# A change to a kernel

A Trainium2 kernel in raw Bass. Each change is traced through the code before it is run; then its result is given, and at the end why.

## The inputs

The reference program's inputs, by name, type and shape:

~~~text
x: float32 [6250, 64]
src: int32 [200000]
dst: int32 [200000]
edge_attr_64: float32 [200000, 64]
L0_gnn_Wl: float32 [64, 64]
L0_gnn_Wr: float32 [64, 64]
L0_gnn_att: float32 [1, 4, 16]
L0_gnn_W1: float32 [64, 128]
L0_gnn_b1: float32 [64]
L0_gnn_W2: float32 [64, 64]
L0_gnn_b2: float32 [64]
L1_gnn_W1: float32 [64, 128]
L1_gnn_b1: float32 [128]
L1_gnn_W2: float32 [128, 64]
L1_gnn_b2: float32 [64]
L1_gnn_bn_gamma: float32 [64]
L1_gnn_bn_beta: float32 [64]
~~~

## The kernel

This version passes the check below. Parts that the changes do not touch are left out, as marked.

~~~python
from contextlib import ExitStack
import numpy as np
import concourse.bass as bass
from concourse import mybir
F32 = mybir.dt.float32
BF16 = mybir.dt.bfloat16
I32 = mybir.dt.int32
ALU = mybir.AluOpType
ACT = mybir.ActivationFunctionType
AX = mybir.AxisListType
P = 128
N, E, D = 6250, 200000, 64
HEADS = 4
DH = D // HEADS
SLOPE = 0.2
LN_EPS = 1e-5
BN_EPS = 1e-5
BLOCKS = -(-N // P)
LAST = N - (BLOCKS - 1) * P
EDGE_TILES = 8
EDGE_GROUP = EDGE_TILES * P
EDGE_GROUPS = -(-E // EDGE_GROUP)
FULL_EDGES = (EDGE_GROUPS - 1) * EDGE_GROUP
TAIL_PARTS = (E - FULL_EDGES) // EDGE_TILES
EDGE_COLS = EDGE_GROUPS * EDGE_TILES
FULL_COLS = EDGE_COLS - EDGE_TILES
GROUP_TILES = 4
GROUP = GROUP_TILES * P
LOG_P, LOG_ROW = 7, 12
ROW = 1 << LOG_ROW
SORT_LOG = LOG_P + LOG_ROW
NODE_BITS = 13
NODE_MASK = (1 << NODE_BITS) - 1
KEY_BIT = 1 << (2 * NODE_BITS + 1)
NO_KEY = float(np.array([KEY_BIT | ((1 << 2 * NODE_BITS) - 1)], np.int32).view(np.float32)[0])
CHUNKS = 13
CHUNK_ROWS = 32
GROUPS = 832
assert GROUPS * GROUP >= 2 * E + BLOCKS * (GROUP - 1) and GROUPS * GROUP <= 1 << SORT_LOG
TILES = GROUPS * GROUP_TILES
CHUNK_GROUPS = GROUPS // CHUNKS
CHUNK_TILES = TILES // CHUNKS
ROW_TILES = CHUNK_TILES // CHUNK_ROWS
SCAN = ROW_TILES * P
STEP_GROUPS = 2
STEP_TILES = STEP_GROUPS * GROUP_TILES
STEP = STEP_TILES * P
STEPS = GROUPS // STEP_GROUPS
CHUNK_STEPS = STEPS // CHUNKS
GATHER_SLOTS = 8
LAG = 4
PAD = GATHER_SLOTS * STEP_TILES
SORTED_STEPS = (1 << SORT_LOG) // STEP
FAR = 8192.0
BIG = 1e30
ACCW = DH + 1
SHIFT = 16384
def at_least(eng, sem, value):
    if isinstance(value, int) and value <= 0:
        return
    eng.wait_ge(sem, value)
def load_blocks(eng, tile, dram, sem):
    full = (BLOCKS - 1) * P
    eng.dma_start(tile[:, 0:BLOCKS - 1, :], dram[0:full, :].rearrange("(b p) f -> p b f", p=P)).then_inc(sem, 16)
    eng.dma_start(tile[0:LAST, BLOCKS - 1, :], dram[full:N, :]).then_inc(sem, 16)
def store_blocks(eng, dram, tile, sem):
    full = (BLOCKS - 1) * P
    eng.dma_start(dram[0:full, :].rearrange("(b p) f -> p b f", p=P), tile[:, 0:BLOCKS - 1, :]).then_inc(sem, 16)
# ... lines 69 to 79 stand in the diff
    chain.link(nc_reduce(dve, m.mean[:, :], x[:, :, :]))
    chain.link(dve.tensor_scalar(m.mean[:, :], m.mean[:, :], 1.0 / D, None, ALU.mult))
    spread = m.mean[:, :].unsqueeze(2).to_broadcast([P, BLOCKS, D])
    chain.link(dve.tensor_tensor(h[:, :, :], x[:, :, :], spread, ALU.subtract))
    chain.link(dve.tensor_tensor(square[:, :, :], h[:, :, :], h[:, :, :], ALU.mult))
    chain.link(nc_reduce(dve, m.var[:, :], square[:, :, :]))
    dve.tensor_scalar(m.var[:, :], m.var[:, :], 1.0 / D, LN_EPS, ALU.mult, ALU.add).then_inc(s_var, 1)
    dve.wait_ge(s_std, turn)
    chain.link(dve.reciprocal(m.rstd[:, :], m.rstd[:, :]))
    chain.link(dve.tensor_tensor(m.mean[:, :], m.rstd[:, :], m.rstd[:, :], ALU.mult))
    chain.link(dve.tensor_tensor(m.mean[:, :], m.mean[:, :], m.var[:, :], ALU.mult))
    chain.link(dve.tensor_scalar(m.mean[:, :], m.mean[:, :], -0.5, 1.5, ALU.mult, ALU.add))
    chain.link(dve.tensor_tensor(m.rstd[:, :], m.rstd[:, :], m.mean[:, :], ALU.mult))
    spread = m.rstd[:, :].unsqueeze(2).to_broadcast([P, BLOCKS, D])
    return dve.scalar_tensor_tensor(h[:, :, :], h[:, :, :], 0.0, spread, ALU.max, ALU.mult)
def nc_reduce(dve, out, in_, op=ALU.add):
    return dve.tensor_reduce(out, in_, AX.X, op)
def build(nc, t, out, stop=None):
    with ExitStack() as whole:
        m = Memory()
        m.nc, m.t, m.out = nc, t, out
        def sb(name, shape, dt, ctx=whole):
            return ctx.enter_context(nc.sbuf_tensor(name, shape, dt))
        def sem(name):
            return whole.enter_context(nc.semaphore(name))
        m.sb, m.sem = sb, sem
        m.bank = [whole.enter_context(nc.psum_tensor(f"bank{i}", [P, 512], F32)) for i in range(8)]
        m.gr_table = nc.dram_tensor("gr_table", (N, D), F32).ap()
        m.h2_table = nc.dram_tensor("h2_table", (N, D), F32).ap()
        m.gl_table = nc.dram_tensor("gl_table", (BLOCKS, P, D), F32).ap()
        m.gr_rows = nc.dram_tensor("gr_rows", (STEPS, P, STEP_TILES * D), F32).ap()
        m.place_rows = nc.dram_tensor("place_rows", (SORTED_STEPS, STEP), BF16).ap()
        m.pen_rows = nc.dram_tensor("pen_rows", (SORTED_STEPS, SCAN), BF16).ap()
        m.h = sb("h_sb", [P, BLOCKS, D], F32)
        m.src = sb("src_sb", [P, EDGE_COLS], I32)
        m.dst = sb("dst_sb", [P, EDGE_COLS], I32)
        m.ident = sb("ident", [P, P], F32)
        m.ident_bf = sb("ident_bf", [P, P], BF16)
        m.ones = sb("ones", [P, P], F32)
        m.iota_row = sb("iota_row", [P, P], F32)
        m.iota_node = sb("iota_node", [P, BLOCKS], F32)
        m.att = sb("att_sb", [P, D], F32)
        m.w1t_out = sb("w1t_out", [D, D], F32)
        m.w1t_h = sb("w1t_h", [D, D], F32)
        m.b1_l0 = sb("b1_l0", [D, 1], F32)
        m.w2t = sb("w2t", [D, D], F32)
        m.b2_l0 = sb("b2_l0", [P, D], F32)
        m.w1_l1 = sb("w1_l1", [D, 2 * D], F32)
        m.b1_l1 = sb("b1_l1", [2 * D, 1], F32)
        m.w2_l1 = sb("w2_l1", [2 * D, D], F32)
        m.cols_l1 = sb("cols_l1", [D, 3], F32)
        m.mean = sb("mean", [P, BLOCKS], F32)
        m.var = sb("var", [P, BLOCKS], F32)
# ... lines 133 to 175 left out
    nc, t, sb, sem, bank = m.nc, m.t, m.sb, m.sem, m.bank
# ... lines 177 to 411 left out
def sort(m, ctx):
    nc, sb, sem, bank = m.nc, m.sb, m.sem, m.bank
    bits = sb("bits", [P, LOG_P], I32, ctx)
    sign = sb("sign", [P, LOG_P + 1], F32, ctx)
    turn = sb("turn", [P, LOG_P + 1], F32, ctx)
# ... lines 417 to 421 left out
    turns = 2 * LOG_P
# ... lines 423 to 426 left out
    with nc.Block() as block:
# ... lines 428 to 431 left out
        def _(dve):
# ... lines 433 to 456 left out
            c.link(dve.tensor_copy(turn[:, 0:1], sign[:, 0:1]))
            c.link(dve.tensor_tensor(turn[:, 1:LOG_P + 1], sign[:, 1:LOG_P + 1], sign[:, 0:LOG_P], ALU.mult))
# ... lines 459 to 462 left out
            c.link(dve.tensor_scalar(m.keys[at][:, :], m.keys[at][:, :], turn[:, 0:1], None, ALU.mult))
            within = [1 << i for i in reversed(range(LOG_ROW))]
            for stage in range(LOG_ROW, SORT_LOG + 1):
# ... lines 466 to 488 left out
                else:
                    passes(within[1:-split], at, 0, ROW)
                    at = (at + LOG_ROW - 1 - split) % 2
                    for half in range(2):
                        passes(within[-split:], at, half * HALF, HALF)
                        done = m.keys[(at + split) % 2][:, half * HALF:(half + 1) * HALF]
                        c.link(dve.tensor_scalar(done, done, turn[:, which + 1:which + 2], None, ALU.mult))
# ... lines 496 to 501 left out
        def _(pe):
            for n in range(turns):
# ... lines 504 to 512 left out
        def _(act):
            for n in range(turns):
# ... lines 515 to 518 left out
def decode(m, ctx, final):
    nc, sb, sem, bank = m.nc, m.sb, m.sem, m.bank
# ... lines 521 to 526 left out
    before = sb("before", [P, 1], F32, ctx)
# ... lines 528 to 539 left out
    with nc.Block() as block:
        @block.sync
        def _(sp):
            sp.wait_ge(s_seg, 1)
            sp.dma_start(before[1:P, :], seg[0:P - 1, ROW - 1:ROW]).then_inc(s_before, 16)
# ... lines 545 to 563 left out
        def _(dve):
            c = Chain(dve, s_chain)
            key = keys[:, :].bitcast(I32)
            c.link(dve.memset(before[:, :], -1.0))
# ... lines 568 to 577 left out
            c.link(dve.tensor_tensor(pad_f[:, 0:1], seg[:, 0:1], before[:, :], ALU.not_equal))
# ... lines 579 to 590 left out
def attention(m, ctx):
    nc, sb, sem, bank = m.nc, m.sb, m.sem, m.bank
    U = GATHER_SLOTS
    V = 4
    outer = CHUNK_STEPS // U
    SW = STEP_TILES * D
    PAIRS = STEP_TILES * HEADS
    rows = [sb(f"rows{k}", [P, STEP_TILES, D], F32, ctx) for k in range(U)]
    rows2 = [sb(f"rows_again{k}", [P, STEP_TILES, D], F32, ctx) for k in range(V)]
    stage = [sb(f"stage{k}", [P, STEP_TILES], I32, ctx) for k in range(U)]
    place_b = [sb(f"place_b{k}", [P, STEP], BF16, ctx) for k in range(V)]
    hot_t = [sb(f"hot_t{k}", [P, STEP], F32, ctx) for k in range(LAG)]
    gl_s = [sb(f"gl_step{k}", [P, STEP_GROUPS, D], F32, ctx) for k in range(U)]
    hot2 = [sb(f"hot_sum{k}", [P, STEP_TILES, P], BF16, ctx) for k in range(LAG)]
    fore = sb("fore", [P, SCAN], F32, ctx)
    z, leaky = (fore[:, i * SW:(i + 1) * SW].rearrange("p (g f) -> p g f", f=D) for i in range(2))
    wide = sb("wide", [P, SW + STEP_TILES * HEADS * ACCW], F32, ctx)
    top = wide[:, 0:SCAN]
    weighed = wide[:, 0:SW].rearrange("p (g f) -> p g f", f=D)
    rest = wide[:, SW:].rearrange("p (g w) -> p g w", g=STEP_TILES)
    terms = sb("terms", [P, PAIRS, ACCW], F32, ctx)
    parts = [sb(f"parts{k}", [P, STEP_TILES, 3, HEADS * ACCW], BF16, ctx) for k in range(LAG)]
    scores = sb("scores", [P, CHUNK_TILES, HEADS], F32, ctx)
    weights = sb("weights", [P, CHUNK_TILES, HEADS], F32, ctx)
    score_s = sb("score_s", [P, SCAN], F32, ctx)
    pen_s = sb("pen_s", [P, SCAN + 1], BF16, ctx)
    edge_cols = sb("edge_cols", [P, 4], F32, ctx)
    init = sb("init", [P, 2], F32, ctx)
    least = sb("least", [1, HEADS, CHUNK_ROWS + 1], F32, ctx)
    latest = sb("latest", [1, HEADS, CHUNK_ROWS + 1], F32, ctx)
    ahead = sb("ahead", [1, HEADS, CHUNK_ROWS + 1], F32, ctx)
    link = sb("link", [1, HEADS, CHUNK_ROWS], F32, ctx)
    back = sb("back", [1, HEADS, CHUNK_ROWS], F32, ctx)
    inits = sb("inits", [1, 2, P], F32, ctx)
    same = sb("same", [1, HEADS], F32, ctx)
    newer = sb("newer", [1, HEADS], F32, ctx)
    again = sb("again", [1, HEADS + 1], F32, ctx)
    again_all = sb("again_all", [P, HEADS + 1], F32, ctx)
    is_node = sb("is_node", [P, 1], F32, ctx)
    factor = sb("factor", [P, HEADS], F32, ctx)
    s_staged = sem("s_staged")
    s_pool = sem("s_pool")
    s_sp = sem("s_sp")
    s_gath = [sem(f"s_gath{k}") for k in range(U)]
    s_store = [sem(f"s_store{k}") for k in range(U)]
    s_load = [sem(f"s_load{k}") for k in range(V)]
    s_place = [sem(f"s_place{k}") for k in range(V)]
    s_gl = [sem(f"s_gl{k}") for k in range(U)]
    s_hot = sem("s_hot")
    s_hi, s_rest, s_mid, s_parts = sem("s_hi"), sem("s_rest"), sem("s_mid"), sem("s_parts")
    s_step = sem("s_step")
    s_z, s_leaky, s_weighed = sem("s_z"), sem("s_leaky"), sem("s_weighed")
    s_score = sem("s_score")
    s_dve_wait = sem("s_dve_wait")
    s_terms = sem("s_terms")
    s_acc = sem("s_acc")
    s_chain = sem("s_att_dve")
    s_pens = sem("s_pens")
    s_sorted = sem("s_sorted")
    s_scores_ps = sem("s_scores_ps")
    s_score_s = sem("s_score_s")
    s_edge, s_edge_ps = sem("s_edge"), sem("s_edge_ps")
    s_inits, s_inits_ps = sem("s_inits"), sem("s_inits_ps")
    s_again_arg, s_again = sem("s_again_arg"), sem("s_again")
# ... lines 655 to 678 stand in the diff
    def place_loads(j, k):
        return (j * (U // V) + k // V + 1) * 16
    with nc.Block() as block:
        @block.gpsimd
        def _(pool):
            def body(j):
                for k in range(U):
                    q = U * j + k
                    at_least(pool, s_store[k], j * 16)
                    at_least(pool, s_z, q - U + 1)
                    pool.wait_ge(s_staged, q + 1)
                    pool.sem_inc(s_pool, 1)
# ... lines 691 to 698 stand in the diff
            def load_place(q, slot):
                at_least(sp, s_hot, q - V + 1)
                sp.dma_start(place_b[slot][:, :], m.place_rows[bass.ds(q, 1), :].to_broadcast([P, STEP])
                             ).then_inc(s_place[slot], 16)
            def load_left(q, slot):
                for i in range(STEP_GROUPS):
                    blk = sp.value_load(m.blk_i[0:1, bass.ds(q * STEP_GROUPS + i, 1)], min_val=0, max_val=BLOCKS - 1)
                    sp.dma_start(gl_s[slot][:, i, :], m.gl_table[bass.ds(blk, 1), :, :].rearrange("b p f -> p (b f)")
                                 ).then_inc(s_gl[slot], 16)
            def body(part, j, first):
                for k in range(U):
                    q, r = U * j + k, U * j + k - CHUNK_STEPS
                    if part.sum:
                        at_least(sp, s_terms, r - V + 1)
                        sp.dma_start(rows2[k % V][:, :, :].rearrange("p g f -> p (g f)"),
                                     m.gr_rows[bass.ds(r, 1), :, :].rearrange("q p f -> p (q f)")
                                     ).then_inc(s_load[k % V], 16)
                    if part.score:
                        load_place(q + LAG + 2, (k + LAG + 2) % V)
                        load_left(q + LAG + 2, (k + LAG + 2) % U)
                        sp.wait_ge(s_gath[k], (j + 1) * 16 * STEP_TILES)
                        sp.dma_start(m.gr_rows[bass.ds(q, 1), :, :].rearrange("q p f -> p (q f)"),
                                     rows[k][:, :, :].rearrange("p g f -> p (g f)")).then_inc(s_store[k], 16)
            for q in range(LAG + 2):
# ... lines 723 to 734 stand in the diff
        @block.tensor
        def _(pe):
            def left(slot, loads):
                pe.wait_ge(s_gl[slot], loads * 16 * STEP_GROUPS)
                for g in range(STEP_TILES):
                    last = pe.matmul(bank[slot % LAG][:, g * D:(g + 1) * D], hot_t[slot % LAG][:, g * P:(g + 1) * P],
                                     gl_s[slot][:, g // GROUP_TILES, :], start=True, stop=True)
                return last
            def scatter(slot):
                for g in range(STEP_TILES):
                    last = pe.matmul(sums_of(slot, g // GROUP_TILES), hot2[slot][:, g, :],
                                     parts[slot][:, g, :, :].rearrange("p w f -> p (w f)"),
                                     start=g % GROUP_TILES == 0, stop=g % GROUP_TILES == GROUP_TILES - 1)
                return last
            def body(part, j, first):
                for k in range(U):
                    q = U * j + k
                    if part.sum:
                        pe.wait_ge(s_parts, q - CHUNK_STEPS + 1)
                    else:
                        pe.wait_ge(s_hot, q + LAG + 1)
                    if part.score:
                        last = left((k + LAG) % U, j + (k + LAG) // U + 1)
                    if part.sum:
                        last = scatter(k % LAG)
                    last.then_inc(s_step, 1)
            def scan(part):
                c = part.c
                pe.wait_ge(s_sorted, c + 1)
                if part.sum:
                    pe.wait_ge(s_acc, c * CHUNK_GROUPS)
                for g in range(ROW_TILES):
                    last = pe.transpose(bank[6 + g // HALF][:, g % HALF * P:(g % HALF + 1) * P], top[:, g * P:(g + 1) * P],
                                        m.ident[:, :])
                last.then_inc(s_scores_ps, 1)
                pe.wait_ge(s_score_s, 2 * (c + 1))
                pe.wait_ge(s_edge, c + 1)
                for v in range(4):
                    last = pe.transpose(bank[6][0:1, v * P:(v + 1) * P], edge_cols[:, v:v + 1], m.ident[:, :])
                last.then_inc(s_edge_ps, 1)
                if part.sum:
                    pe.wait_ge(s_again, c)
                    pe.wait_ge(s_inits, c + 1)
                    pe.matmul(bank[7][:, 2:3 + HEADS], m.ones[0:1, :], again[:, :], start=True, stop=True)
                else:
                    pe.wait_ge(s_inits, c + 1)
                for v in range(2):
                    last = pe.transpose(bank[7][:, v:v + 1], inits[0:1, v, :], m.ident[0:1, 0:1])
                last.then_inc(s_inits_ps, 1)
                pe.wait_ge(s_exp, c + 1)
                for g in range(ROW_TILES):
                    last = pe.transpose(bank[6 + g // HALF][:, g % HALF * P:(g % HALF + 1) * P],
                                        score_s[:, g * P:(g + 1) * P], m.ident[:, :])
                last.then_inc(s_back_ps, 1)
            for q in range(LAG):
# ... lines 790 to 799 stand in the diff
        @block.scalar
        def _(act):
            def load_pens(c):
                for h in range(HEADS):
                    act.dma_start(pen_s[h * CHUNK_ROWS:(h + 1) * CHUNK_ROWS, 0:SCAN],
                                  m.pen_rows[bass.ds(c * CHUNK_ROWS, CHUNK_ROWS), :]).then_inc(s_pens, 16)
            load_pens(0)
            def body(part, j, first):
                if not part.sum:
                    return
                for k in range(U):
                    r = U * j + k - CHUNK_STEPS
                    act.wait_ge(s_terms, r + 1)
                    nc.scalar.copy(parts[k % LAG][:, :, 0, :], terms_by_tile).then_inc(s_hi, 1)
                    act.wait_ge(s_rest, r + 1)
                    nc.scalar.copy(parts[k % LAG][:, :, 1, :], rest[:, :, :]).then_inc(s_mid, 1)
# ... lines 816 to 822 stand in the diff
                nc.scalar.copy(top[:, :].rearrange("p (g h r) -> p g h r", g=ROW_TILES, h=HEADS),
                               scores[:, :, :].rearrange("p (r g) h -> p g h r", g=ROW_TILES)
                               ).then_inc(s_sorted, 1)
                act.wait_ge(s_scores_ps, c + 1)
                nc.scalar.copy(score_s[:, 0:HALF * P], bank[6][:, :]).then_inc(s_score_s, 1)
                if part.sum:
                    act.wait_ge(s_again_arg, c)
# ... lines 830 to 842 stand in the diff
            att = m.att[:, :].unsqueeze(1).to_broadcast([P, STEP_TILES, D])
            places = m.iota_row[:, :].unsqueeze(1).to_broadcast([P, STEP_TILES, P])
            def hot_of(q, slot, place_slot, loads):
                dve.wait_ge(s_place[place_slot], loads)
                dve.tensor_scalar(hot_t[slot][:, :], place_b[place_slot][:, :], m.iota_node[:, 0:1], None, ALU.is_equal
                                  ).then_inc(s_hot, 1)
            def stage_of(k, q):
                return dve.tensor_scalar(stage[k][:, :], m.row_of[:, bass.ds(q * STEP_TILES, STEP_TILES)], 0.0, None,
                                         ALU.add)
            def accumulate(r, slot, i):
                blk = dve.value_load(m.blk_i[0:1, bass.ds(r * STEP_GROUPS + i, 1)], min_val=0, max_val=BLOCKS - 1)
                sums = m.acc[:, bass.ds(blk, 1), :, :].rearrange("p b w f -> p (b w f)")
                at_least(dve, s_acc, STEP_GROUPS * r + i)
                dve.tensor_tensor(sums, sums, sums_of(slot, i), ALU.add).then_inc(s_acc, 1)
            def body(part, j, first):
                for k in range(U):
# ... lines 859 to 867 stand in the diff
                        dve.tensor_tensor(z[:, :, :], bank[k % LAG][:, 0:SW].rearrange("p (g f) -> p g f", f=D),
                                          rows[k][:, :, :], ALU.add).then_inc(s_z, 1)
                    if part.sum:
                        weight = weights[:, bass.ds(tile, STEP_TILES), :].rearrange("p g h -> p (g h)")
                        dve.wait_ge(s_load[k % V], place_loads(j - outer, k))
                        dve.tensor_tensor(terms[:, :, 0:DH],
                                          rows2[k % V][:, :, :].rearrange("p g (h f) -> p (g h) f", f=DH),
                                          weight.unsqueeze(2).to_broadcast([P, PAIRS, DH]), ALU.mult)
                        dve.tensor_copy(terms[:, :, DH:ACCW], weight.unsqueeze(2)).then_inc(s_terms, 1)
                    if add:
                        accumulate(r - LAG, k % LAG, 0)
                    if part.score:
                        hot_of(q + LAG, k % LAG, (k + LAG) % V, place_loads(j, k + LAG))
                        dve.wait_ge(s_z, q + 1)
                        dve.scalar_tensor_tensor(leaky[:, :, :], z[:, :, :], SLOPE, z[:, :, :], ALU.mult,
                                                 ALU.max).then_inc(s_leaky, 1)
                    if add:
                        accumulate(r - LAG, k % LAG, 1)
                    if part.sum:
                        dve.wait_ge(s_hi, r + 1)
                        dve.tensor_tensor(rest[:, :, :], terms_by_tile, parts[k % LAG][:, :, 0, :], ALU.subtract
                                          ).then_inc(s_rest, 1)
                        at = m.place[:, bass.ds(r * STEP_TILES, STEP_TILES)].unsqueeze(2).to_broadcast([P, STEP_TILES, P])
                        dve.tensor_tensor(hot2[k % LAG][:, :, :], places, at, ALU.is_equal)
                    if part.score:
                        dve.wait_ge(s_leaky, q + 1)
                        dve.tensor_tensor(weighed[:, :, :], leaky[:, :, :], att, ALU.mult).then_inc(s_weighed, 1)
                        at_least(dve, s_gath[(k - 1) % U], (j + (k > 0)) * 16 * STEP_TILES)
                        stage_of((k - 1) % U, q + U - 1).then_inc(s_staged, 1)
                    if part.sum:
                        dve.wait_ge(s_mid, r + 1)
                        dve.tensor_tensor(parts[k % LAG][:, :, 2, :], rest[:, :, :], parts[k % LAG][:, :, 1, :], ALU.subtract
                                          ).then_inc(s_parts, 1)
                    if part.score:
                        dve.wait_ge(s_weighed, q + 1)
                        dve.sem_inc(s_dve_wait, 1)
                        nc_reduce(dve, scores[:, bass.ds(tile, STEP_TILES), :].rearrange("p g h -> p (g h)"),
                                  weighed[:, :, :].rearrange("p g (h f) -> p (g h) f", f=DH)).then_inc(s_score, 1)
            def scan(part):
                c = part.c
                down = slice(None, None, -1)
                dve.wait_ge(s_pens, (c + 1) * 16 * HEADS)
                dve.tensor_copy(edge_cols[:, 0:1], pen_s[:, 0:1])
                nc_reduce(dve, edge_cols[:, 1:2], pen_s[:, 1:SCAN], ALU.min)
                dve.wait_ge(s_scores_ps, c + 1)
                dve.tensor_copy(score_s[:, HALF * P:], bank[7][:, :]).then_inc(s_score_s, 1)
                dve.wait_ge(s_score_s, 2 * (c + 1))
                chain.link(dve.tensor_tensor_scan(fore[:, :], pen_s[:, 0:SCAN], score_s[:, :], -BIG, ALU.add, ALU.max))
                chain.link(dve.tensor_tensor_scan(top[:, down], pen_s[:, 1:SCAN + 1][:, down], score_s[:, down], -BIG,
                                                  ALU.add, ALU.max))
                dve.tensor_copy(edge_cols[:, 2:3], fore[:, SCAN - 1:SCAN])
                dve.tensor_copy(edge_cols[:, 3:4], top[:, 0:1]).then_inc(s_edge, 1)
# ... lines 920 to 925 left out
                chain.link(dve.tensor_tensor(link[:, :, 0:CHUNK_ROWS - 1], ahead[:, :, 2:], others[:, :, 0:CHUNK_ROWS - 1],
                                             ALU.add))
                chain.link(dve.tensor_copy(inits[:, 1, :].rearrange("p (h r) -> p h r", h=HEADS)[:, :, 0:CHUNK_ROWS - 1],
                                           ahead[:, :, 2:]))
                chain.link(dve.tensor_scalar(same[:, :], ahead[:, :, 1], 0.0, None, ALU.is_equal))
                chain.link(dve.tensor_tensor_scan(ahead[:, :, :].rearrange("p h r -> p (h r)"),
                                                  least[:, :, :].rearrange("p h r -> p (h r)"),
                                                  latest[:, :, :].rearrange("p h r -> p (h r)"), -BIG, ALU.add, ALU.max))
                chain.link(dve.tensor_tensor_scan(back[:, :, :].rearrange("p h r -> p (h r)")[:, down],
                                                  link[:, :, :].rearrange("p h r -> p (h r)")[:, down],
                                                  bank[6][0:1, 3 * P:4 * P][:, down], -BIG, ALU.add, ALU.max))
                if part.sum:
                    chain.link(dve.tensor_tensor(newer[:, :], latest[:, :, 0], back[:, :, 0], ALU.max))
                    chain.link(dve.tensor_tensor(newer[:, :], latest[:, :, 0], newer[:, :], ALU.subtract))
                    chain.link(dve.tensor_copy(again[:, HEADS:HEADS + 1], m.place[0:1, bass.ds(c * CHUNK_TILES, 1)]))
                    dve.tensor_tensor(again[:, 0:HEADS], newer[:, :], same[:, :], ALU.mult).then_inc(s_again_arg, 1)
                chain.link(dve.tensor_copy(inits[:, 0, :].rearrange("p (h r) -> p h r", h=HEADS), ahead[:, :, 0:CHUNK_ROWS]))
                before = inits[:, 1, :].rearrange("p (h r) -> p h r", h=HEADS)[:, :, 0:CHUNK_ROWS - 1]
                dve.tensor_tensor(before, before, back[:, :, 1:], ALU.add).then_inc(s_inits, 1)
                chain.link(dve.tensor_copy(latest[:, :, 0], ahead[:, :, CHUNK_ROWS]))
                dve.wait_ge(s_inits_ps, c + 1)
                chain.link(dve.tensor_copy(init[:, :], bank[7][:, 0:2]))
                if part.sum:
                    chain.link(dve.tensor_copy(again_all[:, :], bank[7][:, 2:3 + HEADS]))
                chain.link(dve.tensor_tensor_scan(fore[:, :], pen_s[:, 0:SCAN], score_s[:, :], init[:, 0:1], ALU.add, ALU.max))
                chain.link(dve.tensor_tensor_scan(top[:, down], pen_s[:, 1:SCAN + 1][:, down], score_s[:, down], init[:, 1:2],
                                                  ALU.add, ALU.max))
                chain.link(dve.tensor_tensor(top[:, :], top[:, :], fore[:, :], ALU.max))
                dve.tensor_tensor(score_s[:, :], score_s[:, :], top[:, :], ALU.subtract).then_inc(s_arg, 1)
                if part.sum:
                    blk = dve.value_load(m.blk_i[0:1, bass.ds(c * CHUNK_GROUPS, 1)], min_val=0, max_val=BLOCKS - 1)
                    chain.link(dve.tensor_scalar(is_node[:, :], m.iota_node[:, 0:1], again_all[:, HEADS:HEADS + 1], None,
                                                 ALU.is_equal))
                    chain.link(dve.tensor_scalar(factor[:, :], again_all[:, 0:HEADS], -1.0, is_node[:, 0:1], ALU.add,
                                                 ALU.mult))
                    chain.link(dve.tensor_scalar(factor[:, :], factor[:, :], 1.0, None, ALU.add))
                    sums = m.acc[:, bass.ds(blk, 1), :, :].rearrange("p b w (h f) -> p (b w) h f", f=ACCW)
                    chain.link(dve.tensor_tensor(sums, sums, factor[:, :].unsqueeze(1).unsqueeze(3).to_broadcast(
                        [P, 3, HEADS, ACCW]), ALU.mult))
                dve.wait_ge(s_back_ps, c + 1)
                out, in_ = half_of_weights(1)
                dve.tensor_copy(out, in_).then_inc(s_weights_dve, 1)
                dve.wait_ge(s_weights_dve, c + 1)
                dve.wait_ge(s_weights_act, c + 1)
            for k in range(U - 1):
                stage_of(k, k).then_inc(s_staged, 1)
            chain.link(dve.memset(m.acc[:, :, :, :], 0.0))
            dve.memset(pen_s[:, SCAN:SCAN + 1], 0.0)
            dve.memset(least[:, :, :], -BIG)
            dve.memset(latest[:, :, :], -BIG)
            dve.memset(link[:, :, :], -BIG)
            chain.link(dve.memset(inits[:, :, :], -BIG))
            for q in range(LAG):
# ... lines 979 to 985 stand in the diff
                        for g in range(STEP_GROUPS):
# ... lines 987 to 999 stand in the diff
    mixed = sb("mixed", [P, BLOCKS, D], F32, ctx)
    mixed_t = [sb(f"mixed_t{i}", [D, 512], F32, ctx) for i in range(2)]
    normed_t = [sb(f"normed_t{i}", [D, 512], F32, ctx) for i in range(2)]
    hidden_t = [sb(f"hidden_t{i}", [D, 512], F32, ctx) for i in range(2)]
    s_x = sem("s_x_again")
    s_preset = sem("s_x_preset")
    s_layer1 = sem("s_layer1")
    s_chain = sem("s_nodes0_dve")
    s_mixed = sem("s_mixed")
    s_in_ps, s_in = sem("s_in_ps"), sem("s_in")
    s_hid_ps, s_hid = sem("s_hid_ps"), sem("s_hid")
    s_out_ps, s_add = sem("s_out_ps"), sem("s_add")
    s_var, s_std = sem("s_var1"), sem("s_std1")
    s_h2, s_stored = sem("s_h2"), sem("s_h2_stored")
    rounds = [(b, min(4, BLOCKS - b)) for b in range(0, BLOCKS, 4)]
    with nc.Block() as block:
        @block.gpsimd
        def _(pool):
            pool.iota(m.nodes[:, :], [[1, BLOCKS * P]], base=0, channel_multiplier=0,
                      allow_small_or_imprecise_dtypes=True).then_inc(s_layer1, 1)
            pool.memset(m.agg[:, :, :], 0.0).then_inc(s_layer1, 1)
            pool.tensor_copy(m.dst_f[:, :], m.dst[:, :]).then_inc(s_layer1, 1)
            pool.wait_ge(s_layer1, 3)
        @block.sync
        def _(sp):
            sp.wait_ge(s_preset, 1)
            load_blocks(sp, m.x, m.t["x"], s_x)
            sp.wait_ge(s_h2, 1)
            store_blocks(sp, m.h2_table, m.h, s_stored)
            sp.wait_ge(s_stored, 32)
        @block.tensor
        def _(pe):
            def turned(r):
                b, n = rounds[r]
                if r >= 2:
                    pe.wait_ge(s_in, 2 * r - 2)
                for i in range(n):
                    pe.transpose(bank[r % 2][0:D, i * P:(i + 1) * P], mixed[:, b + i, :], m.ident[:, :])
                    last = pe.transpose(bank[6 + r % 2][0:D, i * P:(i + 1) * P], m.h[:, b + i, :], m.ident[:, :])
                last.then_inc(s_in_ps, 1)
            def hidden(r):
                n = rounds[r][1]
                pe.wait_ge(s_in, 2 * r + 2)
                if r >= 2:
                    pe.wait_ge(s_hid, r - 1)
                hid = bank[2 + r % 2][0:D, 0:n * P]
                pe.matmul(hid, m.w1t_out[:, :], mixed_t[r % 2][:, 0:n * P], start=True, stop=False)
                pe.matmul(hid, m.w1t_h[:, :], normed_t[r % 2][:, 0:n * P], start=False, stop=True).then_inc(s_hid_ps, 1)
            def output(r):
                n = rounds[r][1]
                pe.wait_ge(s_hid, r + 1)
                if r >= 2:
# ... lines 1052 to 1110 left out
def messages(m, ctx):
    nc, sb, sem, bank = m.nc, m.sb, m.sem, m.bank
    attrs = m.t["edge_attr_64"]
    U = 4
# ... lines 1115 to 1128 left out
    assert EDGE_GROUPS % U == 0
    last_i = EDGE_GROUPS // U - 1
    def loop(eng, body):
        body(0)
        with eng.Fori(1, last_i) as i:
            body(i)
        body(last_i)
    def steps_before(eng, g):
        return eng.value_load(m.step_of[0:1, bass.ds(g, 1)], min_val=0, max_val=BLOCKS * EDGE_GROUPS)
    with nc.Block() as block:
        @block.gpsimd
        def _(pool):
            def body(i):
                for k in range(U):
                    g = U * i + k
                    at_least(pool, s_first_ps, g - U + 1)
                    at_least(pool, s_done, g - U + 1)
                    pool.wait_ge(s_staged, g + 1)
                    pool.sem_inc(s_pool, 1)
                    for e in range(EDGE_TILES):
                        pool.indirect_dma_start(rows[k][:, e, :], None, m.h2_table[:, :],
                                                bass.IndirectOffsetOnAxis(stage[k][:, e:e + 1], 0)).then_inc(s_gath[k], 16)
            loop(pool, body)
        @block.sync
        def _(sp):
            full = attrs[0:FULL_EDGES, :].rearrange("(g p t) f -> g p (t f)", p=P, t=EDGE_TILES)
            tail = attrs[FULL_EDGES:E, :].rearrange("(p t) f -> p (t f)", t=EDGE_TILES)
            def body(i):
                for k in range(U):
                    g = U * i + k
                    at_least(sp, s_message, g - U + 1)
                    if isinstance(g, int) and g == EDGE_GROUPS - 1:
                        sp.dma_start(edge[k][0:TAIL_PARTS, :, :].rearrange("p t f -> p (t f)"), tail).then_inc(s_edge[k], 16)
                    else:
                        sp.dma_start(edge[k][:, :, :].rearrange("p t f -> p (t f)"),
                                     full[bass.ds(g, 1), :, :].rearrange("g p f -> p (g f)")).then_inc(s_edge[k], 16)
            loop(sp, body)
        @block.tensor
        def _(pe):
            def body(i):
                for k in range(U):
                    g = U * i + k
                    pe.wait_ge(s_message, g + 1)
                    for e in range(EDGE_TILES):
                        last = pe.matmul(bank[k % 2][:, 0:D], hot[k % 2][:, e, :], rows[k][:, e, :], start=e == 0,
                                         stop=e == EDGE_TILES - 1)
                    last.then_inc(s_first_ps, 1)
                    before, end = steps_before(pe, g), steps_before(pe, g + 1)
                    with pe.If_lt(pe.to_reg(before), pe.to_reg(end)), pe.Fori(before, end) as r:
                        pe.wait_ge(s_hot, r + 1)
                        for e in range(EDGE_TILES):
                            last = pe.matmul(bank[2][:, 0:D], hot_more[:, e, :], rows[k][:, e, :], start=e == 0,
                                             stop=e == EDGE_TILES - 1)
                        last.then_inc(s_sum_ps, 1)
            loop(pe, body)
        @block.vector
        def _(dve):
# ... lines 1186 to 1191 left out
            def add_first(g, k, steps):
                blk = dve.value_load(m.first_of[0:1, bass.ds(g, 1)], min_val=0, max_val=BLOCKS - 1)
                sums = m.agg[:, bass.ds(blk, 1), :].rearrange("p b f -> p (b f)")
                at_least(dve, s_agg, steps + g)
                dve.wait_ge(s_first_ps, g + 1)
                dve.tensor_tensor(sums, sums, bank[k][:, 0:D], ALU.add).then_inc(s_agg, 1)
            def body(i):
                for k in range(U):
                    g = U * i + k
                    if not (isinstance(g, int) and g > EDGE_GROUPS - U):
                        at_least(dve, s_gath[(k - 1) % U], (i + (k > 0)) * 16 * EDGE_TILES)
                        stage_of((k - 1) % U, g + U - 1).then_inc(s_staged, 1)
                    before = steps_before(dve, g)
                    blk = dve.value_load(m.first_of[0:1, bass.ds(g, 1)], min_val=0, max_val=BLOCKS - 1)
                    if not (isinstance(g, int) and g == 0):
                        add_first(g - 1, 1 - k % 2, before)
                    hot_of(hot[k % 2], g, blk)
                    dve.wait_ge(s_edge[k], (i + 1) * 16)
                    dve.wait_ge(s_gath[k], (i + 1) * 16 * EDGE_TILES)
                    dve.tensor_tensor(rows[k][:, :, :], rows[k][:, :, :], edge[k][:, :, :], ALU.add).then_inc(s_message, 1)
                    moved = dve.value_load(m.shift[0:1, bass.ds(g, 1)], min_val=SHIFT - BLOCKS * EDGE_GROUPS,
                                           max_val=SHIFT + BLOCKS)
                    end = steps_before(dve, g + 1)
                    with dve.If_lt(dve.to_reg(before), dve.to_reg(end)), dve.Fori(before, end) as r:
                        blk = nc.s_assert_within(r + moved - SHIFT, 0, BLOCKS - 1, skip_runtime_bounds_check_because=
                                                 "the steps of a group are blocks of its dst")
                        hot_of(hot_more, g, blk).then_inc(s_hot, 1)
                        at_least(dve, s_agg, r + g)
                        dve.wait_ge(s_sum_ps, r + 1)
                        sums = m.agg[:, bass.ds(blk, 1), :].rearrange("p b f -> p (b f)")
                        dve.tensor_tensor(sums, sums, bank[2][:, 0:D], ALU.add).then_inc(s_agg, 1)
                    dve.engine_nop().then_inc(s_done, 1)
            for k in range(U - 1):
                stage_of(k, k).then_inc(s_staged, 1)
            loop(dve, body)
            add_first(EDGE_GROUPS - 1, 1, steps_before(dve, EDGE_GROUPS))
def message_nodes(m, ctx):
    nc, sb, sem, bank = m.nc, m.sb, m.sem, m.bank
# ... lines 1230 to 1244 left out
    part = sb("part_sums", [D, len(rounds)], F32, ctx)
    turns = [(b, min(8, BLOCKS - b)) for b in range(0, BLOCKS, 8)]
    with nc.Block() as block:
        @block.tensor
        def _(pe):
# ... lines 1250 to 1278 left out
            for r, (b, n) in enumerate(turns):
# ... lines 1280 to 1310 left out
        def _(dve):
# ... lines 1312 to 1335 left out
            for r, (b, n) in enumerate(turns):
# ... lines 1337 to 1341 left out
        def _(sp):
            sp.wait_ge(s_add, len(turns))
# ... lines 1344 to 1361 left out
~~~

## The check

Each version is built for the chip and then run in the instruction-level simulator with its race detector on. The run must end, and the outputs must be finite and agree with the reference within bounds. A version can fail by a data race, a semaphore race, a deadlock, NaN or inf, wrong values, a read of memory that it has not written, or a refusal by the build. The simulator fills memory that was never written with NaN and refuses most reads of bytes that still belong to an earlier tile. The race detector takes semaphore waits and drains, with what follows from them, as order. Queue order serves between TensorE's matmuls and transposes, except in the row-tile case below; on another engine it does not order a compute instruction's write after an earlier compute instruction's read, whatever the distance. It also counts as data races, when nothing orders them, two engines on one PSUM bank and 32-partition quadrant, reads included; two matmuls from different row tiles of one tiling mode into one bank and quadrant; and two Pool instructions in which different Q7 cores both read or both write the same 16 partitions, the cores being counted from each operand's start partition. A wait on an engine's compute instruction covers its earlier compute instructions. Most reads of SBUF or PSUM bytes last written under another tensor's name are refused, padding included.

## Change 1, to the kernel above

~~~diff
--- before.py
+++ after.py
@@ -69,11 +69,11 @@
     eng.dma_start(dram[full:N, :], tile[0:LAST, BLOCKS - 1, :]).then_inc(sem, 16)
 class Chain:
     def __init__(self, eng, sem):
-        self.eng, self.sem, self.n, self.turns = eng, sem, 0, 0
+        self.eng, self.sem, self.n = eng, sem, 0
     def link(self, ins):
         self.n += 1
         ins.then_inc(self.sem, 1)
-        self.eng.wait_ge(self.sem, self.turns + self.n)
+        self.eng.wait_ge(self.sem, self.n)
 class Memory:
     pass
 def layernorm_steps(m, chain, dve, x, h, square, s_var, s_std, turn):
@@ -655,24 +655,18 @@
     s_arg, s_exp = sem("s_arg"), sem("s_exp")
     s_back_ps = sem("s_back_ps")
     s_weights_act, s_weights_dve = sem("s_weights_act"), sem("s_weights_dve")
-    SCAN_LINKS = 24
     HALF = ROW_TILES // 2
     class Part:
         def __init__(self, c):
-            known = isinstance(c, int)
             self.c = c
-            self.score = not known or c < CHUNKS
-            self.sum = not known or c >= 1
-    def loop(eng, part, body):
-        body(part, part.c * outer, True)
-        with eng.Fori(part.c * outer + 1, part.c * outer + outer) as j:
-            body(part, j, False)
-    def walk(eng, turn):
-        for c in range(2):
+            self.score = c < CHUNKS
+            self.sum = c >= 1
+    def loop(part, body):
+        for i in range(outer):
+            body(part, part.c * outer + i, i == 0)
+    def walk(turn):
+        for c in range(CHUNKS + 1):
             turn(Part(c))
-        with eng.Fori(2, CHUNKS) as c:
-            turn(Part(c))
-        turn(Part(CHUNKS))
     def sums_of(slot, i):
         return bank[4 + slot][:, i * 3 * HEADS * ACCW:(i + 1) * 3 * HEADS * ACCW]
     terms_by_tile = terms[:, :, :].rearrange("p (g h) w -> p g (h w)", h=HEADS)
@@ -691,8 +685,7 @@
                     for g in range(STEP_TILES):
                         pool.indirect_dma_start(rows[k][:, g, :], None, m.gr_table[:, :],
                                                 bass.IndirectOffsetOnAxis(stage[k][:, g:g + 1], 0)).then_inc(s_gath[k], 16)
-            body(0)
-            with pool.Fori(1, CHUNKS * outer) as j:
+            for j in range(CHUNKS * outer):
                 body(j)
         @block.sync
         def _(sp):
@@ -723,12 +716,12 @@
                 load_place(q, q % V)
                 load_left(q, q)
             def turn(part):
-                loop(sp, part, body)
+                loop(part, body)
                 if part.score:
                     for k in range(U):
                         sp.wait_ge(s_store[k], (part.c * outer + outer) * 16)
                     sp.sem_inc(s_sp, 1)
-            walk(sp, turn)
+            walk(turn)
             for q in range(STEPS + LAG + 2 - V, STEPS + LAG + 2):
                 sp.wait_ge(s_place[q % V], (q // V + 1) * 16)
                 sp.wait_ge(s_gl[q % U], (q // U + 1) * 16 * STEP_GROUPS)
@@ -790,10 +783,10 @@
                 pe.wait_ge(s_hot, q + 1)
                 left(q, 1).then_inc(s_step, 1)
             def turn(part):
-                loop(pe, part, body)
+                loop(part, body)
                 if part.score:
                     scan(part)
-            walk(pe, turn)
+            walk(turn)
         def half_of_weights(i):
             return (weights[:, :, :].rearrange("p (r g) h -> p g h r", g=ROW_TILES)[:, i * HALF:(i + 1) * HALF],
                     bank[6 + i][:, :].rearrange("p (g h r) -> p g h r", g=HALF, h=HEADS))
@@ -816,7 +809,7 @@
             def turn(part):
                 c = part.c
                 if part.sum:
-                    loop(act, part, body)
+                    loop(part, body)
                 if not part.score:
                     return
                 act.wait_ge(s_score, (c + 1) * CHUNK_STEPS)
@@ -830,13 +823,13 @@
                     nc.scalar.activation(again[:, 0:HEADS], again[:, 0:HEADS], ACT.Exp).then_inc(s_again, 1)
                 act.wait_ge(s_arg, c + 1)
                 nc.scalar.activation(score_s[:, :], score_s[:, :], ACT.Exp).then_inc(s_exp, 1)
-                if not isinstance(c, int) or c + 1 < CHUNKS:
+                if c + 1 < CHUNKS:
                     load_pens(c + 1)
                 act.wait_ge(s_back_ps, c + 1)
                 out, in_ = half_of_weights(0)
                 nc.scalar.copy(out, in_).then_inc(s_weights_act, 1)
-            walk(act, turn)
-            act.wait_ge(s_pens, (CHUNKS + 1) * 16 * HEADS)
+            walk(turn)
+            act.wait_ge(s_pens, CHUNKS * 16 * HEADS)
         @block.vector
         def _(dve):
             chain = Chain(dve, s_chain)
@@ -859,9 +852,6 @@
                     q, r = U * j + k, U * j + k - CHUNK_STEPS
                     add = part.sum and not (first and k < LAG)
                     tile = q * STEP_TILES - part.c * CHUNK_TILES
-                    if not isinstance(tile, int):
-                        tile = nc.s_assert_within(tile, 0, CHUNK_TILES - STEP_TILES, skip_runtime_bounds_check_because=
-                                                  "a chunk's steps are its tiles")
                     dve.wait_ge(s_step, q + 1)
                     if part.score:
                         dve.wait_ge(s_gath[k], (j + 1) * 16 * STEP_TILES)
@@ -979,7 +969,7 @@
                 hot_of(q, q, q % V, (q // V + 1) * 16)
             def turn(part):
                 c = part.c
-                loop(dve, part, body)
+                loop(part, body)
                 if part.sum:
                     for i in range(LAG):
                         dve.wait_ge(s_step, c * CHUNK_STEPS + CHUNK_STEPS + i + 1)
@@ -987,13 +977,8 @@
                             accumulate((c - 1) * CHUNK_STEPS + CHUNK_STEPS - LAG + i, i, g)
                     dve.wait_ge(s_acc, c * CHUNK_GROUPS)
                 if part.score:
-                    before = chain.n
-                    if not isinstance(c, int):
-                        chain.turns = (c - 2) * SCAN_LINKS
                     scan(part)
-                    if part.sum:
-                        assert chain.n - before == SCAN_LINKS, chain.n - before
-            walk(dve, turn)
+            walk(turn)
 def attention_nodes(m, ctx):
     nc, sb, sem, bank = m.nc, m.sb, m.sem, m.bank
     share = sb("share", [P, BLOCKS * HEADS], F32, ctx)
~~~

### Trace

1. Hunks in order.
   - `Chain` drops `turns`; `link` waits on `self.n`.
   - `attention` drops `SCAN_LINKS` and tests `c` directly in `Part`. `loop(part, body)` becomes a Python loop of `outer` trips, and `walk(turn)` one of `CHUNKS + 1` trips.
   - Pool unrolls `j` over `CHUNKS * outer`. This touches `rows`, `stage`, `s_gath`, `s_store`, `s_z`, `s_staged` and `s_pool`.
   - SP, PE, ACT and DVE call the new `loop` and `walk`.
   - ACT loads penalties only when `c + 1 < CHUNKS`, and its last wait becomes `CHUNKS * 16 * HEADS`.
   - DVE loses the `s_assert_within` on `tile`, the `chain.turns` setting and the link-count assert.
   - No tensor, PSUM bank or semaphore is added, and no shape changes.

2. Sizes. `STEPS` = 832/2 = 416, `CHUNK_STEPS` = 32, `U` = 8, `outer` = 4, `CHUNK_TILES` = 3328/13 = 256 and `CHUNK_GROUPS` = 64. The old `walk` ran c = 0, 1, then `Fori(2, 13)`, then 13. The new one runs 0 to 13, the same fourteen turns. The old `loop` ran j = 4c with first=True, then `Fori(4c+1, 4c+4)`. The new one gives j = 4c..4c+3 with first true only at i = 0. The executed sequence of trips is identical.

3. Are all flags equal? At c=0, score is true and sum false. At c=1..12 both are true. At c=13, score is false and sum true. The old "not known" case gave both true for 2..12. The flags match on all fourteen turns.

4. Does the chain count stay right? The old code traced the c=2 scan once, and the loop waited on `(c - 2) * 24 + n`, with the assert fixing 24 links per summing scan. Now every scan is traced, so `n` grows by 24 each time. If n is n1 after the c=1 scan, the first link at c=3 waits for n1 + 24 + 1. The old formula gave 24 + (n1 + 1), the same number. At c=12 the first link waits for n1 + 240 + 1, also the same under both. The c=0 scan has its own smaller count in both versions. Each `link` attaches its increment to the instruction before the wait, so no wait asks for more than has been issued.

5. Could another printed piece still use `turns` on a Chain? `turns` in `sort` and `message_nodes` is a local name, and no printed line assigns `chain.turns` outside the removed ones. Some users of `Chain` are left out, so this cannot be checked to the last line.

6. Pool. For j=0, `at_least(pool, s_store[k], 0)` returns, and `q - U + 1` is at most 0 for k=0..7, so that returns as well. For j=1, k=0 the waits are store 16, z 1 and staged 9. At j=51, k=7, q=415: store 816, z 408, staged 416. DVE stages 7 in the prologue and one per scoring step, 423 in all. `s_z` reaches 416. `rows[k]` is written only after its store and its z read have finished. That access stays ordered by semaphores alone, without any loop edge.

7. SP. The prologue loads q=0..5 (`LAG + 2`). At c=0, k=0 it loads place 6 into slot 2 and left 6 into slot 6. The last loads are at q=415: row 421 of `place_rows`, which has 524288/1024 = 512 rows. Total place loads are 422, and the closing waits cover q=418..421 with (q // 4 + 1) * 16, so slot 2 waits 1680. Slot 2 holds q=2,6,...,418, which is 105 loads, or 1680. For the sum part at c=1, j=4: r=0..7, so the `s_terms` waits for r<4 are skipped. At c=13, j=55, k=7: r=415, a wait for 412. The reload into `rows2[k % V]` follows that completed read.

8. The store of `gr_rows` at q against its load at r=q-32: at the end of each scoring turn SP waits `(c*4+4)*16` on all eight `s_store`. At c=0 that is 64, four stores per slot. The load at c=1 therefore follows the complete increment, which is the ordering the Trainium skill's DMA page asks for. The wait stands in `turn` unchanged.

9. PE. The prologue gives 4 increments of `s_step`. Body q adds increment q+5, with `left(q+4)` and `scatter(r)`. DVE waits `q + 1` before using `bank[k % LAG]`, which `left(q)` filled. At c=1, i=0, k=4, `accumulate(r-4=0)` needs scatter 0, done in body q=32, increment 37. DVE is at q=36 and waits 37. In the tail it waits c*32+32+i+1. At c=1, i=0 that is 65, the scatter of r=28 in body 60 (60+5=65). Scatter targets `bank[4..7]`, while `scan` uses 6 and 7. `scan` waits `s_acc >= c*64`, and DVE drains all 64c sums before scanning. No new bank overlap appears.

10. Index `tile`. It was bounded by a builder hint and is now an integer: (8j+k)*8 - 256c. At c=5, j=20, k=0 it is 0, and at j=23, k=7 it is 1528-1280=248. `ds(248, 8)` ends at 256, inside `scores` and `weights`. At c=13, j=52..55 the range is again 0..248. The removed hint leaves no index unbounded.

11. Penalties. ACT loads chunk 0 before the walk, then c+1 for c=0..11, making 13 loads of 4 DMAs. The last wait is 13*64 = 832, exactly the total. The old code also loaded chunk 13 inside the `Fori`, hence 14*64. DVE's largest wait is (12+1)*64 = 832, at c=12. Keeping 14*64 would have hung; the hunk lowers it. `load_pens` sits after `act.wait_ge(s_arg, c + 1)`, and `s_arg` follows DVE's last read of `pen_s`.

12. Did the loop edges hide a same-engine hazard? Consider DVE going from j to j+1. The last `nc_reduce` reads `weighed`; the next write to `weighed` follows waits on `s_step`, `s_z` and `s_leaky`, exactly as from k to k+1 within a body. After the last body, `scan` writes `fore`, which aliases `z` and `leaky`. Before that, `s_score_s >= 2(c+1)` leads back through `s_scores_ps`, `s_sorted` and ACT's `s_score >= 32(c+1)`, so all reduces are done. From scan to the next loop, `z` is written after the linked `ALU.max` that reads `fore`, and the last subtract reading `top` is covered by `s_arg`, `s_exp` and `s_back_ps`. Neither boundary rests on a branch.

13. ACT's `s_again` and `s_again_arg`: waits of c at sum turns 1..12, with one increment each, unchanged. Edges in lines 920 to 925 are not printed but lie in code that did not change.

14. Build load. `sp.value_load` now appears 12 + 832 times and DVE's about 832 + 12 times, against about a hundred each in the traced loops. Can registers run out? The old straight stretches already held 16 loads per SP body, but how the builder recycles a register is not shown, and the Trainium skill does not say. Pool holds 3328 gathers statically, though the dynamic count is unchanged. Each engine's program grows, which the instruction fetch handles in blocks; no printed limit is crossed.

15. Callers. All four printed `loop` and `walk` calls drop the engine argument, and `messages` defines its own `loop(eng, body)`. No stale signature remains in the printed lines.

16. Weighing. The unrolled version should execute the same instructions with the same semaphore values, except for one fewer unused penalty load, which the final wait matches. The riskiest access is the reuse of `rows[k]` by Pool gathers across the former loop edge, closed by `at_least(pool, s_store[k], j * 16)` and `at_least(pool, s_z, q - U + 1)`. The residual doubt is a builder limit on registers or program size. The forecast is a pass.

Verdict before the run: it passes the check (chance of passing: 85 in 100).

### Result

The version passed the check. It also gave the right result on a Trainium2 chip.

## Why change 1 passed

A near version deadlocked:

~~~text
DeadlockException: Deadlock detected!
simulate(): machine quiescent with 5 timeline(s) still parked — deadlock:
  The program has branches, so an instruction said to be still to come may never run.
  Core 0: ACT is stuck at I-62734 (UnconditionalBranch, just after kernel.py:808): s_pens (Sem189) is 832 and must be >= 896. Everything found on this core that adds to it has run; ACT I-38037 (DMACopy, kernel.py:797) is the last in program order.
[cut]
~~~

From that version to this one:

~~~diff
--- before.py
+++ after.py
@@ -830,5 +830,5 @@
                 nc.scalar.copy(out, in_).then_inc(s_weights_act, 1)
             walk(turn)
-            act.wait_ge(s_pens, (CHUNKS + 1) * 16 * HEADS)
+            act.wait_ge(s_pens, CHUNKS * 16 * HEADS)
         @block.vector
         def _(dve):
~~~

The riskiest place is the count of penalty loads. `load_pens` adds 4 × 16 = 64 to `s_pens` per call. In the passing kernel, `with eng.Fori(2, CHUNKS) as c:` made `c` a loop value, so `if not isinstance(c, int) or c + 1 < CHUNKS:` loaded on every such trip, including an unused chunk 13 at c = 12. That gave 14 calls and 896, which `(CHUNKS + 1) * 16 * HEADS` expected. Now `for c in range(CHUNKS + 1):` makes every `c` an integer, and `if c + 1 < CHUNKS:` loads only for c = 0 to 11. With `load_pens(0)` that is 13 calls and 832.

The line that keeps it right is `act.wait_ge(s_pens, CHUNKS * 16 * HEADS)`. The near version differs only there, and its message says `s_pens` "is 832 and must be >= 896", with everything found that adds to it already run. The rule comes from the code and the message: a wait above the total of all increments never ends.

The other coupled count is the chain. Formerly one traced scan served c = 2 to 12 and needed `(c - 2) * SCAN_LINKS`. Now each scan is traced, so `self.n` itself grows by 24 per summing scan and `self.eng.wait_ge(self.sem, self.n)` asks for the same values.

The trace in hindsight. The forecast was right. Step 11 decided it: 13 loads of 64 make 832, and it predicted that keeping 14 × 64 would hang, which the near version's run shows. Step 4 closed the chain count: the first link at c = 3 waits for n1 + 25 either way, and at c = 12 for n1 + 241.

Step 5 left open the users of `Chain` in left-out lines, and step 13 passed over left-out lines as unchanged; the pass settles both for this check. Step 14 left open registers and program size after the unrolling, with 844 `value_load` calls each on SP and DVE. The build's acceptance settles that. The correct run on the chip is a separate result, not inferred from the simulator.

To carry over. When a runtime loop is unrolled so that an `isinstance(c, int)` test changes its answer, recount every guarded increment over all turns and compare the total with the final wait. Also check that counters formerly offset per trip now grow by the same amount.
